# A change to a kernel

A Trainium2 kernel in raw Bass. Each change is traced through the code before it is run; then its result is given, and at the end why.

## The inputs

The reference program's inputs, by name, type and shape:

~~~text
L0_attn_x: float32 [4, 1024, 128]
L0_attn_qkv_w: float32 [128, 16, 192]
L0_attn_qkv_b: float32 [16, 192]
L0_attn_out_w: float32 [16, 64, 128]
L0_attn_out_b: float32 [128]
L0_ffn_w_gate: int32 [384, 128]
L0_ffn_w_up: int32 [384, 128]
L0_ffn_w_down: int32 [128, 384]
L1_attn_ln_w: float32 [128]
L1_attn_ln_b: float32 [128]
L1_attn_w_slow: float32 [128, 3088]
L1_attn_w_out: float32 [1024, 128]
L1_ffn_Wg: float32 [128, 8]
L1_ffn_W1: float32 [8, 128, 256]
L1_ffn_b1: float32 [8, 256]
L1_ffn_W2: float32 [8, 256, 128]
L1_ffn_b2: float32 [8, 128]
~~~

## The kernel

This version passes the check below. Parts that the changes do not touch are left out, as marked.

~~~python
import math
from contextlib import ExitStack
import concourse.bass as bass
from concourse import mybir
F32 = mybir.dt.float32
F32R = mybir.dt.float32r
BF16 = mybir.dt.bfloat16
I32 = mybir.dt.int32
ALU = mybir.AluOpType
ACT = mybir.ActivationFunctionType
AX = mybir.AxisListType
P = 128
E = 128
B, S = 4, 1024
ROWS = S // P
H, D = 16, 64
PAIRS = H // 2
HID = 384
NHID = HID // P
# ... lines 20 to 22 left out
GB = ROWS // QG
EPS = 1e-5
SCALE = D ** -0.5
INT_SCALE = 1.0 / 127.0
MASKED = -0.7 * 3.4028234663852886e38
COLUMNS = 2 * PAIRS + X * NXB + 2
def block_kernel(nc, x, qkv_w, qkv_b, out_w, out_b, w_gate, w_up, w_down, ln_w, ln_b, w_slow, w_out,
                 Wg, W1, b1, W2, b2, out):
    top = ExitStack()
    with top:
        def sem(name):
            return top.enter_context(nc.semaphore(name))
        def sbuf(name, shape, dt=F32, where=top):
            return where.enter_context(nc.sbuf_tensor(name, shape, dt))
        def psum(name, shape, dt=F32):
            return top.enter_context(nc.psum_tensor(name, shape, dt))
        pair = [psum("pair0", [P, 1024]), psum("pair1", [P, 1024])]
# ... lines 40 to 42 left out
        x1 = sbuf("x1", [P, B, ROWS, E])
        ident = sbuf("ident", [P, P])
        columns = sbuf("columns", [P, COLUMNS])
        minus_half = sbuf("minus_half", [P, ROWS])
        eps = sbuf("eps", [P, ROWS])
        slow_sb = sbuf("slow_sb", [P, 3, H * D])
        beta_w = sbuf("beta_w", [P, H])
        wout_sb = sbuf("wout_sb", [P, PAIRS, E])
        wg_sb = sbuf("wg_sb", [P, X])
        b2_sb = sbuf("b2_sb", [P, E])
        late_loaded = sem("late_loaded")
        early = (sbuf("nrm", [P, B, E]), sbuf("hat", [P, B, E]), sbuf("nrm_T", [P, B * P]), sbuf("h_T", [P, B * P]),
                 sbuf("score", [P, 2, B, P]), sbuf("score_T", [P, B * P]), sbuf("U", [P, B, B, H]), sbuf("one_col", [P, 1]),
                 sbuf("earlier", [P, X, X]), sbuf("var1", [P, B, ROWS, 2]), sbuf("neg1", [P, B, ROWS]), sbuf("rstd1", [P, 2, B, ROWS]),
                 sbuf("shift1", [P, 2, B, ROWS]), sbuf("small", [P, B * (H + X)]), sbuf("e_buf", [P, 2, H * D]),
                 sbuf("qs", [P, 2, H * D]))
        shared = (sbuf("xn", [P, 2, ROWS, E]), sbuf("w_qk", [P, 2, H * D]), sbuf("xnT", [P, B, S]), sbuf("qk_sb", [P, 2, 2, S]))
        kept = pair, flip, accum, misc, x1, ident, columns, minus_half, eps
        late = slow_sb, beta_w, wout_sb, wg_sb, late_loaded
        with nc.Block() as block:
            ended = layer0(block, sem, sbuf, kept, early, shared, b2_sb, x, qkv_w, qkv_b, out_w, out_b, w_gate, w_up, w_down, ln_w, ln_b,
                           w_slow, w_out, Wg, b1, late)
            layer1(block, sem, sbuf, kept, early, shared, ended, W1, W2, b2_sb, b2, late, out)
UNITS = B * PAIRS
STEP_ROWS = (7,), (6, 0), (5, 1), (4, 2), (3,)
LAST = len(STEP_ROWS) - 1
# ... lines 69 to 85 left out
    def __init__(self, order, last=()):
# ... lines 87 to 108 left out
def layer0(block, sem, sbuf, kept, early, shared, b2_sb, x, qkv_w, qkv_b, out_w, out_b, w_gate, w_up, w_down, ln_w, ln_b, w_slow, w_out, Wg, b1, late):
    nrm, hat, nrm_T, h_T, score, score_T, U, one_col, earlier, var1, neg1, rstd1, shift1, small, e_buf, qs = early
    xn, w_qk, xnT, qk_sb = shared
    pair, flips, accum, misc, x1, ident, columns, minus_half, eps = kept
# ... lines 113 to 141 left out
    misc_at = Tally([
            (('qk', 0, 1), 1), (('qk', 1, 0), 1), (('v', 0), 1), (('v', 1), 1), (('qk', 1, 1), 1),
            (('qk', 0, 0), 1), (('o', 1), -1), (('o', 0), -1),
    ], last=EARLY)
    weighed_at = Tally([
            (('low',), -1), (('high',), -1), (('first',), -1),
    ])
    accum_at = Tally([
            ((1,), -1), ((0,), -1),
    ])
    scaled_at = Tally([
            ((4, 1), -1), ((4, 0), -1), ((2, 1), -1), ((2, 0), -1), ((3, 0), -1), ((3, 1), -1), ((7, 0), 0),
            ((7, 1), 0), ((6, 0), 0), ((6, 1), 0), ((1, 0), 0), ((0, 0), 0), ((1, 1), 0), ((0, 1), 0),
            ((5, 1), 0), ((5, 0), 0),
    ])
    recips_at = Tally([
            ((2,), -1), ((3,), -1), ((7,), 0), ((0,), 0), ((6,), 0), ((1,), 0), ((5,), 0), ((4,), 0),
    ])
    tails = {}
    ctx = ExitStack()
    with ctx:
        def sb(name, shape, dt=F32):
            return sbuf(name, shape, dt, ctx)
        mask = sb("mask", [P, P])
        stage = sb("stage", [COLUMNS, P])
        outb_bc = sb("outb_bc", [P, E])
# ... lines 168 to 174 stand in the diff
        v_sb = sb("v_sb", [P, 2, ROWS, 4 * D])
# ... lines 176 to 181 stand in the diff
        slots_last = sb("slots_last", [P, 2, GB, P])
        att_T = sb("att_T", [P, 2, 512])
        act_gate = sb("act_gate", [P, S])
        hid_T = slots[:, 0:2 * NHID * S].rearrange("p (c j s) -> p c j s", c=2, j=NHID)
        hid_last = e_buf[:, 0, :], e_buf[:, 1, :], qs[:, 0, :]
        raw_flat = probs[:].rearrange("p a b s -> p (a b s)")
        raw = raw_flat[:, 0:3 * HID].bitcast(I32).rearrange("p (w n) -> p w n", w=3)
        raw_f = raw_flat[:, 3 * HID:6 * HID].rearrange("p (w n) -> p w n", w=3)
        x_loaded = [sem(f"x{b}_loaded") for b in range(B)]
        ints_loaded, small_loaded, stage_loaded = sem("ints_loaded"), sem("small_loaded"), sem("stage_loaded")
        qk_loaded, v_loaded, outw_loaded = sem("qk_loaded"), sem("v_loaded"), sem("outw_loaded")
# ... lines 193 to 198 stand in the diff
        xn_ready, xob_ready, xn_flipped, xnT_dve, xnT_act = sem("xn_ready"), sem("xob_ready"), sem("xn_flipped"), sem("xnT_dve"), sem("xnT_act")
        gate_ready, up_ready, silu_ready, hid_kept = sem("gate_ready"), sem("up_ready"), sem("silu_ready"), sem("hid_kept")
        branch_ready, ffn_added = sem("branch_ready"), sem("ffn_added")
        scores_ready, max_ready, probs_ready = sem("scores_ready"), sem("max_ready"), sem("probs_ready")
        flipped, flip_kept = [sem("flipped0"), sem("flipped1")], [sem("flip0_kept"), sem("flip1_kept")]
        misc_made, misc_kept = sem("misc_made"), sem("misc_kept")
        weighed, att_kept = sem("weighed"), sem("att_kept")
        recip_ready, scaled = sem("recip_ready"), sem("scaled")
        second_var, second_rstd, second_step, stats_step = sem("second_var"), sem("second_rstd"), sem("second_step"), sem("stats_step")
        first_normed = sem("first_normed")
        ones_made, u_cleared, score_cleared = sem("ones_made"), sem("u_cleared"), sem("score_cleared")
        earlier_step, earlier_made, b2_cleared = sem("earlier_step"), sem("earlier_made"), sem("b2_cleared")
        x_v = x.rearrange("b (r p) e -> b p r e", p=P)
        qkv_v = qkv_w.rearrange("e h (c d) -> c e h d", c=3)
        qkvb_v = qkv_b.rearrange("(n h) (c d) -> c n h d", h=2, c=3)
        def hidden_of(b, j):
            return hid_last[j] if b == B - 1 else hid_T[:, b % 2, j, :]
        def slot_rows(step, h, f):
            if step == LAST:
                return slots_last[:, h, :, :]
            at = ROWS * 512 * h + 512 * GB * f
            col = P * (STEP_ROWS[step][0] - GB)
            return slots[:, at:at + GB * 512].rearrange("p (k q) -> p k q", q=512)[:, :, col:col + P]
        def done(u):
            return not 0 <= u < UNITS
        @block.sync
        def _(sp):
            for f in range(2):
                sp.dma_start(x1[:, 0, GB * f:GB * (f + 1), :], x_v[0][:, GB * f:GB * (f + 1), :]).then_inc(half_loaded[f], 16)
            for w, src in enumerate((w_gate, w_up)):
                sp.dma_start(raw[:, w, :].rearrange("p (j e) -> p j e", j=NHID),
                             src.rearrange("(j p) e -> p j e", p=P)).then_inc(ints_loaded, 16)
            sp.dma_start(raw[:, 2, :], w_down).then_inc(ints_loaded, 16)
# ... lines 232 to 254 left out
        @block.gpsimd
        def _(pool):
            pool.memset(ident[:], 0.0).then_inc(const_step, 1)
            pool.wait_ge(const_step, 1)
            pool.affine_select(out=ident[:], in_=ident[:], compare_op=ALU.not_equal, fill=1.0, base=0,
                               pattern=[[-1, P]], channel_multiplier=1).then_inc(ident_made, 1)
            pool.memset(minus_half[:], -0.5).then_inc(const_step, 1)
            pool.memset(mask[:], 0.0).then_inc(const_step, 1)
            pool.wait_ge(const_step, 3)
            pool.affine_select(out=mask[:], in_=mask[:], compare_op=ALU.is_ge, fill=MASKED, base=0,
                               pattern=[[-1, P]], channel_multiplier=1).then_inc(mask_made, 1)
            def first_deviation(f):
                part = slice(GB * f, GB * (f + 1))
                pool.wait_ge((var_first, var_ready)[f], 1)
                pool.tensor_tensor(rstd[:, 0, part], mv[:, 0, part, 1], eps[:, part], ALU.add).then_inc(pool_step, 1)
                pool.wait_ge(pool_step, f + 1)
                pool.tensor_tensor(rstd[:, 0, part], rstd[:, 0, part], minus_half[:, part], ALU.pow
                                   ).then_inc((rstd_first, rstd_ready)[f], 1)
            def deviation(b):
                pool.wait_ge(var_ready, b + 1)
                pool.tensor_tensor(rstd[:, b, :], mv[:, b, :, 1], eps[:], ALU.add).then_inc(pool_step, 1)
                pool.wait_ge(pool_step, b + 2)
                pool.tensor_tensor(rstd[:, b, :], rstd[:, b, :], minus_half[:], ALU.pow).then_inc(rstd_ready, 1)
            def add_bias(b):
                pool.wait_ge(xn_ready, min(b + 2, B))
                pool.tensor_tensor(x1[:, b, :, :], x1[:, b, :, :],
# ... lines 281 to 286 stand in the diff
                add_bias(b - 1)
            add_bias(B - 1)
            def constants():
                pool.memset(earlier[:], 1.0).then_inc(earlier_step, 1)
                pool.wait_ge(earlier_step, 1)
                pool.affine_select(out=earlier[:], in_=earlier[:], compare_op=ALU.is_gt, fill=0.0, base=0,
                                   pattern=[[1, X], [-1, X]], channel_multiplier=0).then_inc(earlier_made, 1)
                pool.memset(b2_sb[:], 0.0).then_inc(b2_cleared, 1)
                pool.memset(score[:], 0.0).then_inc(score_cleared, 1)
            def second_deviation(b):
                var, two = var1[:, b, :, 1], rstd1[:, :, b, :]
                pool.wait_ge(second_var, 2 * (b + 1))
                pool.tensor_tensor(two[:, 0, :], var, eps[:], ALU.add)
                pool.tensor_scalar(two[:, 1, :], var, 1.0 + EPS, EPS * EPS, ALU.mult, ALU.add)
                pool.tensor_scalar(neg1[:, b, :], var1[:, b, :, 0], -1.0, None, ALU.mult).then_inc(second_step, 1)
                pool.wait_ge(second_step, 2 * b + 1)
                pool.tensor_tensor(two, two, minus_half[:].unsqueeze(1).broadcast_to([P, 2, ROWS]), ALU.pow).then_inc(second_step, 1)
                pool.wait_ge(second_step, 2 * b + 2)
                pool.tensor_tensor(shift1[:, :, b, :], two, neg1[:, b, :].unsqueeze(1).broadcast_to([P, 2, ROWS]),
                                   ALU.mult).then_inc(second_rstd, 1)
            def scale(u, row, h):
                if done(u):
                    return
                scaled_at.meet(u, row, h)
                lo, hi = place_of(row)
                part = probs_last[:, h, :] if step_of(row) == LAST else probs[:, h, step_of(row) % 2, lo:hi]
                pool.wait_ge(recip_ready, recips_at(u, row))
                pool.tensor_scalar(part, part, recip[:, u % 2, row, h:h + 1], 0.0, ALU.mult, ALU.add).then_inc(scaled, 1)
            def unit(u):
                scale(u - 1, 4, 1)
                scale(u - 1, 4, 0)
                scale(u - 1, 2, 1)
                scale(u - 1, 2, 0)
                scale(u - 1, 3, 0)
                scale(u - 1, 3, 1)
                scale(u, 7, 0)
                scale(u, 7, 1)
                if u > PAIRS and u % PAIRS == 2 and u < UNITS:
                    second_deviation(u // PAIRS - 1)
                scale(u, 6, 0)
                scale(u, 6, 1)
                scale(u, 1, 0)
                scale(u, 0, 0)
                scale(u, 1, 1)
                scale(u, 0, 1)
                scale(u, 5, 1)
                scale(u, 5, 0)
# ... lines 334 to 336 left out
            tails["gpsimd"] = scale
        @block.scalar
        def _(act):
            def keep_flip(u, step, h, f, bank):
# ... lines 341 to 347 left out
                act.activation(slot_rows(step, h, f), flips[bank][:].rearrange("p (k q) -> p k q", q=P), ACT.Copy
                               ).then_inc(flip_kept[bank], 1)
            def keep_first(key):
                n = P * (B - 1)
                act.wait_ge(misc_made, misc_at(UNITS, *key))
                if key == EARLY[0]:
                    act.activation(nrm_T[:, 0:n], misc[:, 0:n], ACT.Copy).then_inc(misc_kept, 1)
                else:
                    act.activation(h_T[:, 0:n], misc[:, 0:n], ACT.Identity, bias=columns[:, COLUMNS - 1:COLUMNS],
                                   scale=columns[:, COLUMNS - 2:COLUMNS - 1]).then_inc(misc_kept, 1)
            def keep_part(u, c, half):
                if u == UNITS and ("qk", c, half) in EARLY:
                    keep_first(("qk", c, half))
                if done(u):
                    return
                act.wait_ge(misc_made, misc_at(u, "qk", c, half))
                bias = (bq8, bk)[c][:, u % PAIRS:u % PAIRS + 1]
                act.activation(qk_sb[:, u % 2, c, 512 * half:512 * (half + 1)], misc[:], ACT.Identity, bias=bias,
                               scale=(SCALE, 1.0)[c]).then_inc(misc_kept, 1)
            def softmax(u, row, h):
# ... lines 368 to 382 left out
                act.activation(dst, pair[h][:, lo:hi], ACT.Exp, bias=neg_max[:, u % 2, row, h:h + 1],
                               accum_out=row_sum[:, u % 2, row, h:h + 1]).then_inc(probs_ready, 1)
            def keep_att(u, g):
# ... lines 386 to 390 left out
                act.activation(att_T[:, g, :], accum[:], ACT.Copy).then_inc(att_kept, 1)
            def first_norms(s):
                n = at_of(0)
                act.wait_ge(second_rstd, s + 1)
                for k, dst in enumerate((nrm, hat)):
                    last = act.activation(dst[:, s, :], x1[:, s, n, :], ACT.Identity, bias=shift1[:, k, s, n:n + 1],
                                          scale=rstd1[:, k, s, n:n + 1])
                last.then_inc(first_normed, 1)
            def unit(u):
# ... lines 400 to 405 left out
                softmax(u, 6, 0)
                keep_flip(u - 1, 4, 1, 0, 0)
                softmax(u, 0, 1)
                softmax(u, 0, 0)
                softmax(u, 6, 1)
                keep_flip(u, 0, 1, 1, 0)
                keep_flip(u, 0, 0, 1, 1)
                keep_flip(u, 0, 0, 0, 0)
                keep_flip(u - 1, 4, 0, 0, 1)
                softmax(u, 5, 0)
                softmax(u, 1, 0)
                softmax(u, 5, 1)
                softmax(u, 1, 1)
                keep_att(u - 1, 0)
                keep_part(u + 1, 1, 1)
                keep_flip(u, 1, 1, 0, 1)
                keep_flip(u, 1, 1, 1, 0)
                keep_part(u + 1, 0, 0)
                keep_flip(u, 1, 0, 1, 0)
                softmax(u, 4, 1)
                softmax(u, 4, 0)
                keep_flip(u, 2, 0, 0, 0)
                softmax(u, 2, 0)
                softmax(u, 2, 1)
                keep_flip(u, 2, 0, 1, 0)
                softmax(u, 3, 0)
# ... lines 432 to 464 stand in the diff
            keep_part(0, 0, 0)
            silu(3, 2)
            for u in range(UNITS):
                unit(u)
            tails["scalar"] = keep_flip, keep_att
        @block.vector
        def _(dve):
            def keep_flip(u, step, h, f, bank):
                if done(u):
                    return
                dve.wait_ge(flipped[bank], flips_at[bank](u, step, h, f))
                if u and step != LAST:
                    dve.wait_ge(weighed, weighed_at(u - 1, ("low", "high")[f]))
                if u and step and (f or step == LAST):
                    dve.wait_ge(weighed, weighed_at(u - 1, "first"))
                dve.tensor_copy(slot_rows(step, h, f), flips[bank][:].rearrange("p (k q) -> p k q", q=P)
                                ).then_inc(flip_kept[bank], 1)
            def keep_first(key):
                n = P * (B - 1)
                dve.wait_ge(misc_made, misc_at(UNITS, *key))
                if key == EARLY[0]:
                    dve.tensor_copy(nrm_T[:, 0:n], misc[:, 0:n]).then_inc(misc_kept, 1)
                else:
                    dve.tensor_scalar(h_T[:, 0:n], misc[:, 0:n], columns[:, COLUMNS - 2:COLUMNS - 1], columns[:, COLUMNS - 1:COLUMNS],
                                      ALU.mult, ALU.add).then_inc(misc_kept, 1)
            def keep_part(u, c, half):
                if u == UNITS and ("qk", c, half) in EARLY:
                    keep_first(("qk", c, half))
                if done(u):
                    return
                dve.wait_ge(misc_made, misc_at(u, "qk", c, half))
                bias = (bq8, bk)[c][:, u % PAIRS:u % PAIRS + 1]
                dve.tensor_scalar(qk_sb[:, u % 2, c, 512 * half:512 * (half + 1)], misc[:], (SCALE, 1.0)[c], bias,
                                  ALU.mult, ALU.add).then_inc(misc_kept, 1)
            def cover(u, row, h):
# ... lines 500 to 504 left out
                dve.tensor_tensor(pair[h][:, hi - P:hi], pair[h][:, hi - P:hi], mask[:], ALU.add).then_inc(covered, 1)
            def maximum(u, row, h):
# ... lines 507 to 512 left out
                dve.tensor_reduce(out=neg_max[:, u % 2, row, h:h + 1], in_=pair[h][:, lo:hi], axis=AX.X,
# ... lines 514 to 566 left out
            def unit(u):
# ... lines 568 to 577 left out
                if u == 0:
                    add_branch(B - 2)
# ... lines 580 to 590 left out
                if u == 0:
                    add_branch(B - 1, (0,))
# ... lines 593 to 613 left out
                if u == 0:
                    add_branch(B - 1, (1,))
# ... lines 616 to 636 left out
            def statistics(b):
                dve.wait_ge(x_loaded[b], 16)
                dve.wait_ge(var_ready, b)
                for r in range(ROWS):
                    last = dve.bn_stats(stats[:, r, :], x1[:, b, r, :])
                last.then_inc(dve_step, 1)
                dve.wait_ge(dve_step, b + 2)
                for r in range(ROWS):
                    last = dve.bn_aggr(mv[:, b, r, :], stats[:, r, :])
                last.then_inc(var_ready, 1)
            def first_half(f):
                rows = range(GB * f, GB * (f + 1))
                dve.wait_ge(half_loaded[f], 16)
                for r in rows:
                    last = dve.bn_stats(stats[:, r, :], x1[:, 0, r, :])
                last.then_inc(dve_step, 1)
                dve.wait_ge(dve_step, f + 1)
                for r in rows:
                    last = dve.bn_aggr(mv[:, 0, r, :], stats[:, r, :])
                last.then_inc((var_first, var_ready)[f], 1)
            def first_norm(f):
                dve.wait_ge((rstd_first, rstd_ready)[f], 1)
                for r in range(GB * f, GB * (f + 1)):
                    last = dve.tensor_scalar(xn[:, 0, r, :], x1[:, 0, r, :], mv[:, 0, r, 0:1], rstd[:, 0, r:r + 1],
                                             ALU.subtract, ALU.mult)
                last.then_inc((xn_first, xn_ready)[f], 1)
            def norm(b):
                dve.wait_ge(rstd_ready, b + 1)
                if b >= 2:
                    dve.wait_ge(xn_flipped, 2 * (b - 1))
                for r in range(ROWS):
                    last = dve.tensor_scalar(xn[:, b % 2, r, :], x1[:, b, r, :], mv[:, b, r, 0:1], rstd[:, b, r:r + 1],
                                             ALU.subtract, ALU.mult)
                last.then_inc(xn_ready, 1)
# ... lines 671 to 676 stand in the diff
                if b == 2:
                    dve.wait_ge(branch_ready, 2)
                dve.tensor_tensor(hidden_of(b, j), pair[1][:], act_gate[:], ALU.mult).then_inc(hid_kept, 1)
            def add_branch(b, halves=(0, 1)):
                dve.wait_ge(xob_ready, b + 1)
                for f in halves:
                    dve.wait_ge(branch_ready, 2 * b + f + 1)
                    rows, src = x1[:, b, GB * f:GB * (f + 1), :], accum if b == B - 1 else flips[f]
                    dve.tensor_tensor(rows, src[:].rearrange("p (r e) -> p r e", r=GB), rows, ALU.add).then_inc(ffn_added, 1)
            dve.memset(eps[:], EPS)
            first_half(0)
            first_half(1)
            first_norm(0)
            first_norm(1)
            keep_xnT(0)
            dve.wait_ge(setup_flipped, 2)
            dve.tensor_copy(columns[:], pair[1][:, 512:512 + COLUMNS]).then_inc(columns_kept, 1)
            dve.wait_ge(columns_kept, 1)
            dve.tensor_scalar(bq8, bq8, SCALE, None, ALU.mult).then_inc(bq_scaled, 1)
            statistics(1)
# ... lines 697 to 721 stand in the diff
            keep_values(0, 1)
            multiply(3, 1)
            multiply(3, 2)
            for u in range(UNITS):
                unit(u)
            tails["vector"] = keep_flip, keep_att, invert, add_part
        @block.tensor
        def _(pe):
            pe.wait_ge(ident_made, 1)
            for _ in range(20):
                pe.matmul(flips[1][:, 0:P], lhsT=ident[:], rhs=ident[:], start=True, stop=True)
            pe.wait_ge(ints_scaled, 1)
            for w, dst in enumerate((accum, misc)):
                for j in range(NHID):
                    last = pe.transpose(dst[:, P * j:P * (j + 1)], raw_f[:, w, j * P:(j + 1) * P], ident[:])
            last.then_inc(setup_flipped, 1)
            pe.wait_ge(stage_loaded, 16 * 5)
            for j in range(NHID):
                pe.transpose(pair[1][:, j * P:(j + 1) * P], raw_f[:, 2, j * P:(j + 1) * P], ident[:])
            pe.transpose(pair[1][:, 512:512 + COLUMNS], stage[:], ident[0:COLUMNS, 0:COLUMNS]).then_inc(setup_flipped, 1)
            def flip_xn(b):
                if b:
                    pe.wait_ge(xn_ready, b + 1)
                if b >= 2:
                    pe.wait_ge(ffn_added, 2 * (b - 1))
                for f in range(2):
                    if b == 0:
                        pe.wait_ge((xn_first, xn_ready)[f], 1)
                    for r in range(GB):
                        last = pe.transpose(flips[f][:, P * r:P * (r + 1)], xn[:, b % 2, GB * f + r, :], ident[:])
                    last.then_inc(xn_flipped, 1)
            def hidden(b, j):
                n = b * NHID + j
                for h, w_T in enumerate((gate_T, up_T)):
                    if h == 0 and n:
                        pe.wait_ge(silu_ready, n)
                    elif h and n:
                        pe.wait_ge(hid_kept, n)
                    elif h:
                        pe.wait_ge(weights_kept, 3)
                        pe.wait_ge(columns_kept, 1)
# ... lines 763 to 772 stand in the diff
                for f in halves:
                    if b == B - 1 and f:
                        pe.wait_ge(ffn_added, 2 * b + f)
                    dst = accum if b == B - 1 else flips[f]
                    for r in range(GB):
                        at = P * (GB * f + r)
                        for j in range(NHID):
                            last = pe.matmul(dst[:, P * r:P * (r + 1)], lhsT=hidden_of(b, j)[:, at:at + P], rhs=down_T[:, P * j:P * (j + 1)],
                                             start=j == 0, stop=j == NHID - 1)
                    last.then_inc(branch_ready, 1)
            def flip_first(key, src):
                use = misc_at(UNITS, *key)
                misc_at.meet(UNITS, *key)
                pe.wait_ge(misc_kept, use - 1)
                pe.wait_ge(first_normed, B - 1)
                for s in range(B - 1):
                    last = pe.transpose(misc[:, P * s:P * (s + 1)], src[:, s, :], ident[:])
                last.then_inc(misc_made, 1)
            def project(u, c, half):
                if u == UNITS and ("qk", c, half) in EARLY:
                    flip_first(("qk", c, half), (nrm, hat)[EARLY.index(("qk", c, half))])
                if done(u):
                    return
                use = misc_at(u, "qk", c, half)
                misc_at.meet(u, "qk", c, half)
                if use > 1:
                    pe.wait_ge(misc_kept, use - 1)
                n = u % PAIRS
                pe.matmul(misc[:], lhsT=w_qk[:, c, P * n:P * (n + 1)], rhs=xnT[:, u // PAIRS, 512 * half:512 * (half + 1)],
                          start=True, stop=True).then_inc(misc_made, 1)
            def project_values(u, i):
# ... lines 804 to 811 left out
                for r in range(2):
                    last = pe.matmul(misc[:, 256 * r:256 * (r + 1)], lhsT=xnT[:, b, P * (2 * c + r):P * (2 * c + r + 1)],
                                     rhs=w_v[:, P * n:P * (n + 2)], start=True, stop=True)
                last.then_inc(misc_made, 1)
            def score(u, step, bank):
# ... lines 817 to 819 left out
                if step == 0:
                    pe.wait_ge(misc_kept, max(misc_at(u, "qk", c, half) for c in range(2) for half in range(2)))
# ... lines 822 to 828 left out
                for r in rows:
                    lo, hi = place_of(r)
                    a, z = max(lo, 512 * bank), min(hi, 512 * (bank + 1))
                    heads = [(h, slice(D * h, D * (h + 1))) for h in range(2)]
                    for h, part in heads:
                        last = pe.matmul(pair[h][:, a:z], lhsT=q[part, P * r:P * (r + 1)], rhs=k[part, a - lo:z - lo],
                                         start=True, stop=True)
                last.then_inc(scores_ready, 1)
            def flip(u, step, h, f, bank):
# ... lines 838 to 848 left out
                for k in range(GB):
                    last = pe.transpose(flips[bank][:, P * k:P * (k + 1)], src[:, P * k:P * (k + 1)], ident[:])
# ... lines 851 to 915 left out
            def unit(u):
# ... lines 917 to 919 left out
                if u == 0:
                    pe.wait_ge(silu_ready, B * NHID)
                    pe.wait_ge(hid_kept, B * NHID)
                score(u, 0, 1)
                score(u, 0, 0)
                if u == 0:
                    branch(B - 2)
# ... lines 927 to 933 left out
                if u == 0:
                    branch(B - 1, (0,))
# ... lines 936 to 940 left out
                score(u, 2, 0)
                flip(u, 0, 0, 0, 0)
                flip(u - 1, 4, 0, 0, 1)
                project_values(u + 1, 1)
                flip(u, 1, 0, 0, 0)
                flip(u, 0, 1, 0, 1)
                project(u + 1, 1, 1)
                if u == 0:
                    branch(B - 1, (1,))
                weigh_first(u - 1)
                score(u, 3, 1)
                score(u, 3, 0)
                flip(u, 1, 1, 0, 1)
                flip(u, 1, 1, 1, 0)
                project(u + 1, 0, 0)
                flip(u, 2, 1, 0, 1)
                flip(u, 1, 0, 1, 0)
                join(u - 1, 1)
                flip(u, 2, 0, 0, 0)
                flip(u, 2, 1, 1, 1)
                join(u - 1, 0)
                score(u, 4, 0)
                flip(u, 2, 0, 1, 0)
            flip_xn(0)
            hidden(0, 0)
# ... lines 966 to 991 stand in the diff
            project(0, 1, 1)
            hidden(3, 1)
            project(0, 0, 0)
            hidden(3, 2)
            pe.wait_ge(outw_loaded, 16)
            for u in range(UNITS):
                unit(u)
            tails["tensor"] = flip, weigh_high, weigh_first, join
        first_over = (ones_made, u_cleared, score_cleared, earlier_made, b2_cleared, (xn_flipped, 2 * B),
                      (misc_made, max(misc_at(UNITS - 1, "qk", c, half) for c in range(2) for half in range(2))))
        last_out = max(misc_at(UNITS - 1, "o", g) for g in range(2))
        return (first_over, (misc_made, last_out), (misc_kept, misc_at(UNITS, *EARLY[1])),
                (scores_ready, UNITS * len(scores_at.order)),
                [(flip_kept[k], UNITS * len(flips_at[k].order)) for k in range(2)] + [(att_kept, 2 * UNITS)]
                + [(probs_ready, UNITS * len(exps_at.order))] * 2,
                (misc_kept, max(misc_at(UNITS - 1, "v", i) for i in range(2))),
                (weighed, max(weighed_at(UNITS - 2, key) for key in ("low", "high", "first"))),
                (misc_kept, last_out), second_var, second_rstd, second_step, tails)
HIGH = 1
ADDED = (
    (("expert", 0), ("expert", 1), ("expert", 2), ("expert", 3), ("expert", 4), ("expert", 5), ("expert", 6), ("expert", 7), ("join",)),
    (("expert", 0), ("expert", 1), ("expert", 2), ("expert", 3), ("expert", 4), ("expert", 5), ("expert", 6), ("expert", 7), ("join",)),
    (("expert", 0), ("expert", 1), ("expert", 2), ("expert", 3), ("expert", 4), ("expert", 5), ("expert", 6), ("expert", 7), ("join",)),
    (("expert", 0), ("expert", 1), ("expert", 2), ("expert", 3), ("expert", 5), ("expert", 4), ("expert", 6), ("expert", 7), ("join",)),
    (("expert", 0), ("expert", 1), ("expert", 2), ("expert", 3), ("expert", 4), ("expert", 5), ("expert", 6), ("expert", 7), ("join",)),
# ... lines 1017 to 1109 left out
def layer1(block, sem, sbuf, kept, early, shared, ended, W1, W2, b2_sb, b2, late, out):
    pair, flip, accum, misc, x1, ident, columns, minus_half, eps = kept
    slow_sb, beta_w, wout_sb, wg_sb, late_loaded = late
    nrm, hat, nrm_T, h_T, score, score_T, U, one_col, earlier, var1, neg1, rstd1, shift1, small, e_buf, qs = early
# ... lines 1114 to 1119 left out
    places = [flip[0], flip[1], accum, pair[0], pair[1]]
    given_at = [Uses(keys) for keys in (
[
# ... lines 1123 to 1240 left out
    ctx = ExitStack()
    with ctx:
        def sb(name, shape, dt=F32):
            return sbuf(name, shape, dt, ctx)
# ... lines 1245 to 1249 left out
        above = sb("above", [P, B, X, X])
        equal = sb("equal", [P, B, X, X])
        prod = [sb("prod0", [P, 2 * B - 3, HD]), sb("prod1", [P, 2 * B - 1, HD])]
        sig = sb("sig", [P, 2, B * H])
        beta = sb("beta", [P, 2, B, H])
        gate = sb("gate", [P, B, X])
        rank = sb("rank", [P, B, X])
        tmp = sb("tmp", [P, B, B, H])
        mixed = sb("mixed", [P, B, H])
        M_2 = sb("M_2", [P, B - 1, H])
        M_3 = sb("M_3", [P, B - HIGH, H])
# ... lines 1261 to 1276 left out
        terms = [sb("terms0", [P, B - 1, HD]), sb("terms1", [P, B, HD])]
        outs_T = sb("outs_T", [P, B, PAIRS, P])
        hid = sb("hid", [P, 2, NXB, B * P])
# ... lines 1280 to 1513 left out
        def _(act):
            def keep_nrm(t):
# ... lines 1516 to 1520 left out
                act.activation(nrm_T[:, P * (B - 1) * (t == 0):], places[k][:, P * (B - 1) * (t == 0):], ACT.Copy).then_inc(place_kept[k], 1)
            def keep_hat(t):
# ... lines 1523 to 1527 left out
                act.activation(h_T[:, P * (B - 1) * (t == 0):], places[k][:, P * (B - 1) * (t == 0):], ACT.Identity, bias=lnb_col, scale=lnw_col).then_inc(place_kept[k], 1)
            def keep_small(t):
# ... lines 1530 to 1534 left out
                act.activation(small[:], places[k][:, 0:B * (H + X)], ACT.Copy).then_inc(place_kept[k], 1)
            def keep_scores(t):
# ... lines 1537 to 1540 left out
                act.activation(score_T[:], places[k][:], ACT.Copy).then_inc(place_kept[k], 1)
            def keep_row(t, r, j):
# ... lines 1543 to 1546 left out
                act.activation(outs_T[:, r, PAIRS // 2 * j:PAIRS // 2 * (j + 1), :].rearrange("p n q -> p (n q)"), places[k][:], ACT.Copy).then_inc(place_kept[k], 1)
# ... lines 1548 to 1555 left out
            def keep_values(t, s):
# ... lines 1557 to 1561 left out
                act.activation(vs[:, s, :], places[k][:], ACT.Copy).then_inc(place_kept[k], 1)
            def norm(t):
# ... lines 1564 to 1568 left out
                for s in range(B) if t else (B - 1,):
                    last = act.activation(nrm[:, s, :], row_of(t, s), ACT.Identity, bias=shift1[:, 0, s, at_of(t):at_of(t) + 1],
                                          scale=rstd1[:, 0, s, at_of(t):at_of(t) + 1])
                last.then_inc(nrm_ready, 1)
            def second_norm(t):
# ... lines 1574 to 1577 left out
                for s in range(B) if t else (B - 1,):
                    last = act.activation(hat[:, s, :], row_of(t, s), ACT.Identity, bias=shift1[:, 1, s, at_of(t):at_of(t) + 1],
                                          scale=rstd1[:, 1, s, at_of(t):at_of(t) + 1])
                last.then_inc(hat_ready, 1)
            def betas(t):
# ... lines 1583 to 1586 left out
                act.activation(sig[:, 0, :], small[:, 0:B * H], ACT.Relu, scale=-1.0).then_inc(beta_low, 1)
                act.activation(sig[:, 1, :], small[:, 0:B * H], ACT.Abs).then_inc(beta_low, 1)
                act.wait_ge(beta_low, 3 * t + 2)
                act.activation(sig[:], sig[:], ACT.Exp, scale=-1.0).then_inc(beta_low, 1)
# ... lines 1591 to 1595 left out
            def exps(t, s, c):
# ... lines 1597 to 1602 left out
                act.activation(e_buf[:, c, :], places[k][:], ACT.Relu, scale=-1.0).then_inc(low_ready, 1)
                act.wait_ge(low_ready, exps_at(t, s, c))
                act.activation(e_buf[:, c, :], e_buf[:, c, :], ACT.Exp, scale=-1.0).then_inc(e_ready, 1)
# ... lines 1606 to 1965 left out
        def _(dve):
# ... lines 1967 to 1996 left out
            def logits(t):
# ... lines 1998 to 2002 left out
                dve.tensor_tensor(gate[:], z, over(z_max), ALU.subtract).then_inc(logit_ready, 1)
# ... lines 2004 to 2444 left out
        def _(pe):
# ... lines 2446 to 2474 left out
            def project(t, s, c):
                k, use = given(t, "project", s, c)
                given_at[k].meet(t, "project", s, c)
                pe.wait_ge(*(free_first[k] if use == 1 else (place_kept[k], use - 1)))
                if t or s == B - 1:
                    n, each = given(t, "hat")
                    pe.wait_ge(place_kept[n], each)
                else:
                    pe.wait_ge(*early_kept)
                for half in range(2):
                    last = pe.matmul(places[k][:, 512 * half:512 * (half + 1)], lhsT=h_T[:, P * s:P * (s + 1)],
                                     rhs=slow_sb[:, c, 512 * half:512 * (half + 1)], start=True, stop=True)
                last.then_inc(place_made[k], 1)
            def hidden(t, e, j):
                k, use = given(t, "hidden", e, j)
                given_at[k].meet(t, "hidden", e, j)
                pe.wait_ge(*(free_first[k] if use == 1 else (place_kept[k], use - 1)))
                n, each = given(t, "nrm")
                pe.wait_ge(place_kept[n], each)
                if t == 0:
                    pe.wait_ge(experts_loaded, 48)
                pe.matmul(places[k][:], lhsT=w1_sb[:, e, P * j:P * (j + 1)], rhs=nrm_T[:], start=True,
                          stop=True).then_inc(place_made[k], 1)
# ... lines 2498 to 2972 left out
def kernel(**inputs):
# ... lines 2974 to 2982 left out
    out = nc.dram_tensor("out_0", (B, S, E), F32, kind="ExternalOutput").ap()
# ... lines 2984 to 2986 left out
~~~

## The check

Each version is built for the chip and then run in the instruction-level simulator with its race detector on. The run must end, and the outputs must be finite and agree with the reference within bounds. A version can fail by a data race, a semaphore race, a deadlock, NaN or inf, wrong values, a read of memory that it has not written, or a refusal by the build. The simulator fills memory that was never written with NaN and refuses most reads of bytes that still belong to an earlier tile.

## Change 1, to the kernel above

~~~diff
--- before.py
+++ after.py
@@ -168,7 +168,7 @@
         bv_bc = sb("bv_bc", [P, H * D])
         w_v = sb("w_v", [P, H * D])
         outw_sb = sb("outw_sb", [P, PAIRS, E])
-        gate_T, up_T, down_T = sb("gate_T", [P, HID]), sb("up_T", [P, HID]), sb("down_T", [P, HID])
+        gate_T, up_T, down_T = sb("gate_T", [P, HID], F32R), sb("up_T", [P, HID], F32R), sb("down_T", [P, HID])
         stats = sb("stats", [P, ROWS, 6])
         mv = sb("mv", [P, B, ROWS, 2])
         rstd = sb("rstd", [P, B, ROWS])
@@ -176,6 +176,8 @@
         neg_max = sb("neg_max", [P, 2, ROWS, 2])
         row_sum = sb("row_sum", [P, 2, ROWS, 2])
         recip = sb("recip", [P, 2, ROWS, 2])
+        with ExitStack() as front:
+            hi_T, lo_T = ([sbuf(f"{name}{k}", [P, S], F32R, front) for k in range(2)] for name in ("hi_T", "lo_T"))
         probs = sb("probs", [P, 2, 2, S])
         probs_last = sb("probs_last", [P, 2, 512])
         slots = sb("slots", [P, (2 * ROWS + 1) * 512])
@@ -193,6 +195,7 @@
         covered, ident_made, mask_made, const_step = sem("covered"), sem("ident_made"), sem("mask_made"), sem("const_step")
         ints_scaled, setup_flipped, bq_scaled = sem("ints_scaled"), sem("setup_flipped"), sem("bq_scaled")
         weights_kept, columns_kept = sem("weights_kept"), sem("columns_kept")
+        hi_kept, lo_pool, lo_dve = sem("hi_kept"), sem("lo_pool"), sem("lo_dve")
         half_loaded = [sem("half0_loaded"), sem("half1_loaded")]
         var_first, rstd_first, xn_first = sem("var_first"), sem("rstd_first"), sem("xn_first")
         dve_step, var_ready, pool_step, rstd_ready = sem("dve_step"), sem("var_ready"), sem("pool_step"), sem("rstd_ready")
@@ -281,6 +284,8 @@
                                    outb_bc[:].unsqueeze(1).broadcast_to([P, ROWS, E]), ALU.add).then_inc(xob_ready, 1)
             first_deviation(0)
             first_deviation(1)
+            pool.wait_ge(hi_kept, 1)
+            pool.tensor_tensor(lo_T[0][:], xnT[:, 0, :], hi_T[0][:].bitcast(F32), ALU.subtract).then_inc(lo_pool, 1)
             pool.wait_ge(small_loaded, 16)
             for b in range(1, B):
                 deviation(b)
@@ -432,33 +437,51 @@
                 softmax(u, 3, 1)
             def keep_xnT(b):
                 act.wait_ge(xn_flipped, 2 * b + 2)
+                if b:
+                    act.activation(xnT[:, b, 0:512], flips[0][:], ACT.Copy)
                 act.activation(xnT[:, b, 512:1024], flips[1][:], ACT.Copy).then_inc(xnT_act, 1)
+            def keep_hi(b):
+                if b == 0:
+                    act.wait_ge(xnT_dve, 1)
+                    act.wait_ge(xnT_act, 1)
+                    act.activation(hi_T[0][:], xnT[:, 0, :], ACT.Copy).then_inc(hi_kept, 1)
+                    return
+                if b >= 2:
+                    act.wait_ge(up_ready, NHID * (b - 1))
+                for f in range(2):
+                    act.wait_ge(xn_flipped, 2 * b + f + 1)
+                    act.activation(hi_T[b % 2][:, 512 * f:512 * (f + 1)], flips[f][:], ACT.Copy).then_inc(hi_kept, 1)
             def silu(b, j):
                 act.wait_ge(gate_ready, b * NHID + j + 1)
                 if b or j:
                     act.wait_ge(hid_kept, b * NHID + j)
-                act.activation(act_gate[:], pair[0][:], ACT.Silu).then_inc(silu_ready, 1)
+                act.activation(act_gate[:], pair[0][:], ACT.Silu, scale=INT_SCALE).then_inc(silu_ready, 1)
             act.wait_ge(ints_loaded, 48)
-            act.activation(raw_f, raw, ACT.Copy, scale=INT_SCALE).then_inc(ints_scaled, 1)
+            act.activation(raw_f[:, 0:2, :], raw[:, 0:2, :], ACT.Copy)
+            act.activation(raw_f[:, 2, :], raw[:, 2, :], ACT.Copy, scale=INT_SCALE * INT_SCALE).then_inc(ints_scaled, 1)
             act.wait_ge(setup_flipped, 1)
             act.activation(gate_T[:], accum[:, 0:HID], ACT.Copy).then_inc(weights_kept, 1)
             act.activation(up_T[:], misc[:, 0:HID], ACT.Copy).then_inc(weights_kept, 1)
             keep_xnT(0)
             act.wait_ge(setup_flipped, 2)
             act.activation(down_T[:], pair[1][:, 0:HID], ACT.Copy).then_inc(weights_kept, 1)
+            keep_hi(0)
             silu(0, 0)
             silu(0, 1)
+            keep_hi(1)
+            silu(0, 2)
             keep_xnT(1)
-            silu(0, 2)
             silu(1, 0)
             silu(1, 1)
+            keep_hi(2)
+            silu(1, 2)
             keep_xnT(2)
-            silu(1, 2)
             act.wait_ge(bq_scaled, 1)
             silu(2, 0)
             silu(2, 1)
+            keep_hi(3)
+            silu(2, 2)
             keep_xnT(3)
-            silu(2, 2)
             silu(3, 0)
             keep_part(0, 1, 1)
             silu(3, 1)
@@ -671,6 +694,11 @@
             def keep_xnT(b):
                 dve.wait_ge(xn_flipped, 2 * b + 1)
                 dve.tensor_copy(xnT[:, b, 0:512], flips[0][:]).then_inc(xnT_dve, 1)
+            def keep_lo(b):
+                for f in range(2):
+                    part = slice(512 * f, 512 * (f + 1))
+                    dve.wait_ge(hi_kept, 2 * b + f)
+                    dve.tensor_tensor(lo_T[b % 2][:, part], flips[f][:], hi_T[b % 2][:, part].bitcast(F32), ALU.subtract).then_inc(lo_dve, 1)
             def multiply(b, j):
                 dve.wait_ge(silu_ready, b * NHID + j + 1)
                 dve.wait_ge(up_ready, b * NHID + j + 1)
@@ -697,25 +725,27 @@
             multiply(0, 0)
             norm(1)
             multiply(0, 1)
-            keep_xnT(1)
+            keep_lo(1)
+            statistics(2)
             multiply(0, 2)
-            statistics(2)
             norm(2)
             multiply(1, 0)
-            add_branch(0)
+            add_branch(0, (0,))
             multiply(1, 1)
-            keep_xnT(2)
-            multiply(1, 2)
+            add_branch(0, (1,))
+            keep_lo(2)
             dve.wait_ge(v_loaded, 32)
             dve.wait_ge(bq_scaled, 1)
             statistics(3)
+            multiply(1, 2)
             norm(3)
             multiply(2, 0)
             keep_part(0, 0, 1)
-            add_branch(1)
+            add_branch(1, (0,))
             multiply(2, 1)
+            add_branch(1, (1,))
             keep_part(0, 1, 0)
-            keep_xnT(3)
+            keep_lo(3)
             multiply(2, 2)
             keep_values(0, 0)
             multiply(3, 0)
@@ -763,10 +793,24 @@
                     else:
                         pe.wait_ge(weights_kept, 1)
                     for half in range(2):
-                        if h == 0 and n == 0:
-                            pe.wait_ge((xnT_dve, xnT_act)[half], 1)
-                        last = pe.matmul(pair[h][:, 512 * half:512 * (half + 1)], lhsT=w_T[:, P * j:P * (j + 1)],
-                                         rhs=xnT[:, b, 512 * half:512 * (half + 1)], start=True, stop=True)
+                        part = slice(512 * half, 512 * (half + 1))
+                        if n == 0:
+                            if h == 0:
+                                pe.wait_ge((xnT_dve, xnT_act)[half], 1)
+                            last = pe.matmul(pair[h][:, part], lhsT=w_T[:, P * j:P * (j + 1)].bitcast(F32), rhs=xnT[:, b, part],
+                                             start=True, stop=True)
+                        else:
+                            pe.wait_ge(hi_kept, 2 * b + half if b else 1)
+                            last = pe.matmul(pair[h][:, part], lhsT=w_T[:, P * j:P * (j + 1)], rhs=hi_T[b % 2][:, part],
+                                             start=True, stop=False)
+                    for half in range(2 if n else 0):
+                        part = slice(512 * half, 512 * (half + 1))
+                        if b:
+                            pe.wait_ge(lo_dve, 2 * b - 1 + half)
+                        else:
+                            pe.wait_ge(lo_pool, 1)
+                        last = pe.matmul(pair[h][:, part], lhsT=w_T[:, P * j:P * (j + 1)], rhs=lo_T[b % 2][:, part],
+                                         start=False, stop=True)
                     last.then_inc((gate_ready, up_ready)[h], 1)
             def branch(b, halves=(0, 1)):
                 pe.wait_ge(hid_kept, (b + 1) * NHID)
@@ -966,26 +1010,25 @@
             hidden(0, 1)
             flip_xn(1)
             hidden(0, 2)
-            pe.wait_ge(xnT_dve, 2)
+            hidden(1, 0)
             pe.wait_ge(xnT_act, 2)
-            hidden(1, 0)
-            branch(0)
+            branch(0, (0,))
             hidden(1, 1)
+            branch(0, (1,))
             flip_xn(2)
             hidden(1, 2)
             pe.wait_ge(qk_loaded, 32)
             pe.wait_ge(v_loaded, 32)
-            pe.wait_ge(xnT_dve, 3)
+            project(0, 0, 1)
+            hidden(2, 0)
             pe.wait_ge(xnT_act, 3)
-            hidden(2, 0)
-            project(0, 0, 1)
-            branch(1)
+            branch(1, (0,))
             hidden(2, 1)
+            branch(1, (1,))
             project(0, 1, 0)
             flip_xn(3)
             hidden(2, 2)
             project_values(0, 0)
-            pe.wait_ge(xnT_dve, 4)
             pe.wait_ge(xnT_act, 4)
             hidden(3, 0)
             project_values(0, 1)
~~~

### Trace

1. Hunks in order.
 - `gate_T`, `up_T` become F32R.
 - `hi_T`, `lo_T` (four [128,1024] F32R tiles) are taken on `front`, which closes before `probs` is allocated.
 - Semaphores `hi_kept`, `lo_pool`, `lo_dve` are added.
 - Pool computes `lo_T[0]` for batch 0.
 - ACT gains `keep_hi`, and `keep_xnT` copies both halves for b>=1. The integer scale moves to Silu and to `raw_f[:, 2, :]`. The ACT order changes.
 - DVE gains `keep_lo`, loses `keep_xnT(1..3)`, splits `add_branch`, and moves `statistics(2)` and `multiply(1, 2)`.
 - PE's `hidden` runs hi and lo matmuls. Its `xnT_dve` waits go, `branch` is split, and `project(0, 0, 1)` moves up.

2. Which bytes do the front tiles share? Four tiles of 4096 B are 16384 B, and `probs` is 2*2*1024*4 = 16384 B, so they fall exactly under `probs` and do not reach `probs_last` or `slots` (`hid_T`). Offsets: hi0 0–4096, hi1 4096–8192, lo0 8192–12288, lo1 12288–16384. Inside `probs`, `raw` takes 0–4608 and `raw_f` 4608–9216, so hi0, hi1 and lo0 overlap staged weights. Peak space does not grow. Use of a tensor after its context has closed also occurs through `tails`, which layer 1 calls after `ctx` ends.

3. Can a front tile be written while the raw weights are still needed? ACT writes hi0 after its own `setup_flipped` >= 2 wait. That increment sits on PE's last setup transpose, behind all reads of `raw_f`; those follow `ints_scaled`, behind ACT's reads of `raw`. hi1 is written later on ACT. Pool writes lo0 after `pool.wait_ge(hi_kept, 1)`, which carries the same order. DMA into `raw` is covered by `ints_loaded` 48.

4. At the other end, ACT's first Exp into `probs` belongs to unit 0. PE issues `score(0, ...)` after `hidden(3, 2)` and after `pe.wait_ge(hid_kept, B * NHID)`, so hi/lo reads have completed through `up_ready` and the multiplies. DVE's last read of hi1 is `keep_lo(3)`, ahead of `multiply(3, 0)`; ACT's `silu(3, 2)` waits `hid_kept` 11. The bytes are free by then.

5. Counts. `hi_kept`: one for b=0, then 2,3; 4,5; 6,7. PE waits `2 * b + half`: b=1 gives 2,3 and b=3 gives 6,7. `lo_dve`: 1,2; 3,4; 5,6, and PE waits `2 * b - 1 + half`, the same values. `keep_lo` waits `2 * b + f`. Each semaphore has one incrementing engine, so no foreign increment can meet a wait.

6. Reuse of hi0 by b=2: `act.wait_ge(up_ready, NHID * (b - 1))` is 3, the end of `hidden(0, 2)`, which itself needed `lo_pool` 1 and so Pool's read of hi0. For b=3 the wait is 6, the end of `hidden(1, 2)`, behind `lo_dve` 2. lo0 and lo1 are rewritten only after the new `hi_kept`, and inherit this order.

7. Who still reads `flips` when `branch` overwrites it? For batch 1 the readers are ACT `keep_hi(1)`, ACT `keep_xnT(1)` and DVE `keep_lo(1)`. Before `branch(0, (0,))`, PE has passed `hi_kept` 3, `lo_dve` 2 and `xnT_act` 2, the last placed on the second of two ACT copies. Batch 2 has 5, 4 and 3; batch 3 has 7, 6 and 4. `flip_xn(2)` waits `ffn_added` 2 and `flip_xn(3)` waits 4, so split `add_branch` reads are covered. `flip_xn(1)` follows `hidden(0, 0)`, which keeps both `xnT` waits.

8. Are two engines on one bank at once? `keep_lo(1)` on DVE reads `flips[0]`, then `flips[1]`. ACT's `keep_xnT(1)` reads the same banks after `silu(0, 2)`, whose waits are `gate_ready` 3 and `hid_kept` 2; neither needs `lo_dve`. Nothing orders these reads. The Trainium skill's PSUM page states that ScalarE and VectorE reads of one bank × quadrant collide on silicon. Both are reads of unchanged bytes, so no value depends on order in a byte-based race check; whether the simulator reports read against read is not shown. The softmax packing also puts two rows in one bank (row 6 at 0–896, row 0 at 896–1024) with ACT exp and DVE maximum both reading `pair[h]`; the waits between are left out. This stays a risk, not an established failure.

9. Deadlock, first trips. Pool needs `hi_kept` 1; ACT gets there from `xn_flipped` 2, `setup_flipped` 2 and `xnT_dve` 1, all fed by Pool work placed before that wait. PE `hidden(0, 1)` needs `lo_pool` 1; `flip_xn(1)` needs `xn_ready` 2, from DVE after `multiply(0, 0)`; ACT `keep_hi(1)` needs `xn_flipped` 3 and 4. DVE's `multiply(0, 1)` needs `silu_ready` 2, before `keep_hi(1)` on ACT.

10. Middle trip. DVE: `multiply(1, 0)`, half 0 add (`branch_ready` 1), `multiply(1, 1)`, half 1 add, `keep_lo(2)`. PE: `hidden(1, 0)`, branch half 0, `hidden(1, 1)`, branch half 1, `flip_xn(2)`: matching orders. ACT's `keep_hi(2)` follows `silu(1, 1)`, and `hidden(1, 2)` needs only `silu_ready` 5 and `hid_kept` 5. `hidden(2, 0)` then needs `hid_kept` 6 from `multiply(1, 2)`, after `norm` inputs already available.

11. Last trip. `project(0, 0, 1)` first uses `misc`, freed by `weights_kept` 3, and reads batch 0 of `xnT`. DVE keeps it after `multiply(2, 0)`. `project(0, 1, 0)` waits `misc_kept` 1, then `flip_xn(3)`, `keep_hi(3)`, `keep_lo(3)`, `multiply(2, 2)`. `xnT_act` 4 comes after `silu(2, 2)`. No cycle appears.

12. Arithmetic. Gate and up weights stay integers, cast into F32R tiles; `silu` applies 1/127 and down carries 1/127², covering up and down. Hi plus the rounded remainder keeps precision. The hi matmul has `start=True` per bank and lo has `start=False` in the same bank, so it accumulates. The n=0 pass uses F32 views and the same integers.

13. Operands: `keep_lo` has one PSUM and one SBUF input; Pool touches SBUF only; every F32R matmul input is written as F32R. The Trainium skill does not say how Pool rounds to that type.

14. Weighing: no wrong count, lifetime or cycle was found. The riskiest new access is hi/lo over `probs`, closed by `setup_flipped` 2 at the front and by PE's order before the first scores at the end. The unordered paired reads of `flips` remain the main doubt. The version is expected to pass.

Verdict before the run: it passes the check (chance of passing: 70 in 100).

### Result

The version failed with a data race.

~~~text
PsumBankConflict: PSUM bank conflict (core 0): Activation READ(flip0) and the earlier DVE READ(flip0) both use PSUM bank 4, partitions 0-31, and nothing orders them: the earlier instruction is DVE instruction #55 and engine Activation is only synchronized with DVE instructions through #54.
Prior Instruction I-4760 : DVE TensorTensor wait:S[hi_kept]>=2 out=[dt.float32r@lo_T1_set:[[1024, 128], [1, 512]]] in=[dt.float32@flip0_set:[[512, 128], [1, 512]], dt.float32@hi_T1_set:[[1024, 128], [1, 512]]] op=AluOpType.subtract  update:S[lo_dve]++1
Current Instruction I-1190 : ACT Activation wait:S[xn_flipped]>=4 out=[dt.float32@xnT_set+1024:[[4096, 128], [1, 512]]] in=[dt.float32@flip0_set:[[512, 128], [1, 512]], 0, 1, 0] func=ActivationFunctionType.Copy 
~~~

## Trying a fix

Step 8 found this. DVE #55, I-4760, is the half-0 subtraction of `keep_lo(1)`. Activation I-1190 is `keep_xnT(1)`'s new `flips[0]` copy; its `xn_flipped` wait orders only PE's writes. Both halves of batches 1 to 3 need ACT to wait on `lo_dve`.

~~~diff
--- before.py
+++ after.py
@@ -439,4 +439,5 @@
                 act.wait_ge(xn_flipped, 2 * b + 2)
                 if b:
+                    act.wait_ge(lo_dve, 2 * b)
                     act.activation(xnT[:, b, 0:512], flips[0][:], ACT.Copy)
                 act.activation(xnT[:, b, 512:1024], flips[1][:], ACT.Copy).then_inc(xnT_act, 1)
~~~

`lo_dve` reaches 2, 4 and 6 after the second half of `keep_lo(1)`, `keep_lo(2)` and `keep_lo(3)`, so both ACT copies follow both DVE reads. Each `keep_lo` needs only the earlier `keep_hi` and stands before `multiply(0, 2)`, `multiply(1, 2)` or `multiply(2, 2)`, so no cycle closes. One engine raises the semaphore. Space is unchanged. A numerical fault of the F32R split, or a conflict in left-out code, could still show; neither looks likely. Chance of passing: 86 in 100.

The patched version passed the check.

The pass bears out that the missing order was the reported fault, and shows no second one. The report names batch 1 only; for batches 2 and 3 the same gap is read from the code, and the one line orders all three, so the run does not test them apart. The patched version was not run on a chip. The argument above that no cycle closes left out DVE's queue: `keep_lo(2)` and `keep_lo(3)` also stand behind `add_branch`, whose `branch` on PE waits for `xnT_act` 2 and 3. Those counts come from the `keep_xnT` of the batch before, so there is still no cycle. The patch cures it and keeps the whole change. It gives up overlap: ACT's `flips[0]` copy now also waits for DVE's `flips[1]` subtraction. Waits for `2 * b - 1` before the first copy and `2 * b` before the second would keep that, untested.

## Why change 1 failed

The Trainium skill's PSUM page counts ScalarE-read with VectorE-read on one bank × quadrant as a collision: measured on 20 of 20 executes, with mostly wrong data, so a chip is at risk whenever the two overlap in time; this kernel on a chip is not run. Before the change, DVE's `keep_xnT` copied only `flips[0]` and ACT's only `flips[1]`, so the banks stayed apart.

The trace in hindsight. Step 8 named the exact pair and said "Nothing orders these reads", then set it aside because "no value depends on order in a byte-based race check". That model of the checker was assumed. The check fails a version by a data race, and the result files this bank conflict under that name; the page that step cites counts reads against reads. With the missing edge already found, step 14 should have ranked it as the failure.

The same gap stood for the later batches. `silu(1, 2)` waits `hid_kept` 5 and `silu(2, 2)` waits `hid_kept` 8, each count raised on DVE before the matching `keep_lo`. The patched version's one line serves all three.

Step 10 is loose: `hidden(1, 2)` also waits `hi_kept` 2 and 3 and `lo_dve` 1 and 2. Step 8's second worry, softmax against the maximum, is not touched by the change, and no report names it.

To carry over. When a change lets two different engines access the same PSUM bank and quadrant, look for a wait, or a chain of waits, that orders the two accesses. Two reads of unchanged bytes, by ScalarE and VectorE, need that order too.
